# A change to a kernel

A Trainium2 kernel in raw Bass. Each change is traced through the code before it is run; then its result is given, and at the end why.

## The inputs

From the reference program:

~~~python
kernel_name = 'mk_decoder_preln_d1_seqx_r4_9a8624'
~~~

The reference program's inputs, by name, type and shape:

~~~text
x: float32 [8, 512, 256]
ctx_1024: float32 [8, 64, 256]
itok_BxS_8_8191: int32 [8, 512]
itok_BxS2_1_8191: int32 [8, 64]
mask_BxSxS2_if1: int32 [8, 512, 64]
L0_attn_Wq: float32 [256, 256]
L0_attn_Wk: float32 [256, 256]
L0_attn_Wv: float32 [256, 256]
L0_attn_Wf: float32 [256, 256]
L0_attn_g_norm_w: float32 [64]
L0_attn_Wo: float32 [256, 256]
L0_xattn_W_q: float32 [256, 256]
L0_xattn_W_k: float32 [256, 256]
L0_xattn_W_v: float32 [256, 256]
L0_xattn_W_o: float32 [256, 256]
L0_ffn_Wr: float32 [256, 8]
L0_ffn_W1: float32 [8, 256, 1024]
L0_ffn_W3: float32 [8, 256, 1024]
L0_ffn_W2: float32 [8, 1024, 256]
~~~

## The kernel

This version passes the check below. Parts that the changes do not touch are left out, as marked.

~~~python
from contextlib import ExitStack
import concourse.bass as bass
import numpy as np
from concourse import mybir
ALU = mybir.AluOpType
ACT = mybir.ActivationFunctionType
AX = mybir.AxisListType
F32 = mybir.dt.float32
I32 = mybir.dt.int32
U32 = mybir.dt.uint32
F32R = mybir.dt.float32r
BF16 = mybir.dt.bfloat16
P = 128
B, T, D = 8, 512, 256
NCH = B * T // P
CPB = T // P
KT = D // P
H, M = 4, 64
PAIRS1 = H // 2
GATE_NORM = 8.0
EPS = 1e-5
XH, XD, KL = 16, 16, 64
HPT = P // XD
PAIRS = XH // 2
VW = 2 * XD + 2
XSCALE = 1.0 / 4.0
HIDDEN = 1.0e38
E, F, TOPK = 8, 1024, 2
CAP = -(-B * T * TOPK * 5 // (4 * E))
SLOTS = E * CAP
GS = 256
GPE = CAP // GS
NG = E * GPE
GPL = 2 * GPE
FT = F // P
CLAMP = 10000.0
X2_LAG = 3
LAGS = 4
PARTS = 3
ONES_AT = KL
PLACES_AT = KL + PARTS
BIAS_ROWS = KL + PARTS + PARTS * PARTS
ROW = D + 2
# ... lines 44 to 49 stand in the diff
                  xwq_t, xwk_t, xwv_t, xwo_t, wr, w1, w3, w2, out):
    key_dram = nc.dram_tensor("key_biases", (3, B * XH, KL), BF16, kind="Internal").ap()
    query_dram = nc.dram_tensor("query_places", (NCH, PARTS * PARTS, P), BF16, kind="Internal").ap()
    xe_dram = nc.dram_tensor("expert_rows", (SLOTS, ROW), F32, kind="Internal").ap()
    ctx = ExitStack()
    with ctx:
        def sb(name, shape, dt=F32):
            return ctx.enter_context(nc.sbuf_tensor(name, shape, dt))
        def sem(name):
            return ctx.enter_context(nc.semaphore(name))
        ident = sb("ident", [P, P])
        half = sb("half", [P, P])
        neg_half = sb("neg_half", [P, 4])
        idle_v, idle_g = sb("idle_v", [P, 1]), sb("idle_g", [P, 3])
        before_experts = ExitStack()
        def setup(name, shape, dt=F32):
            return before_experts.enter_context(nc.sbuf_tensor(name, shape, dt))
        slope_of, slope = setup("slope_of", [P, B, XH]), setup("slope", [P, 1])
        kp_i = setup("kp_i", [P, KL], I32)
        kp, kp_top, kb = setup("kp", [P, KL]), setup("kp_top", [P, 1]), setup("kb", [P, PARTS, KL])
        kb_part = setup("kb_part", [P, PARTS, KL], BF16)
        sl, sl_part = setup("sl", [P, PARTS, XH]), setup("sl_part", [P, PARTS, XH], BF16)
        sl_wide = setup("sl_wide", [P, PARTS, XH, KL], BF16)
        qp_i, qp = setup("qp_i", [P, NCH], I32), setup("qp", [P, NCH])
        qp_row = setup("qp_row", [P, PARTS, P])
        qp_part = setup("qp_part", [P, PARTS, P], BF16)
        before_experts.close()
        raw_of = {m: sb(f"raw{m}", [P, 2, 4 * D]) for m in (1, 2, 0)}
        raw = [raw_of[m] for m in range(3)]
        w_even = [[sb(f"w{m}_even_{part}", [P, 2, 4 * D], F32R) for part in ("hi", "lo")] for m in range(3)]
# ... lines 80 to 85 left out
        before = part1("before", [P, P], BF16)
# ... lines 87 to 91 left out
        expert_no = part1("expert_no", [P, E])
# ... lines 93 to 97 left out
        wr_s = part1("wr_s", [P, KT, E])
# ... lines 99 to 148 left out
        r_lg, top, top_i = part1("r_lg", [P, E]), part1("top", [P, 8]), part1("top_i", [P, 8], U32)
        top_f = part1("top_f", [P, 2])
        hot = part1("hot", [P, 2, E])
        both = part1("both", [P, E], BF16)
        taken = part1("taken", [P, E])
        place = part1("place", [P, E])
        place_h = part1("place_h", [P, 2, E])
# ... lines 156 to 161 left out
        w_odd = [[sb(f"w{m}_odd_{part}", [P, 2, 4 * D], F32R) for part in ("hi", "lo")] for m in range(3)]
        w_s = [w_even, w_odd]
        xe = sb("xe", [P, 2, 2, ROW])
        about = sb("about", [P, 2, 2, 2])
        token = [[sb(f"token{i}{a}", [P, 1], U32) for a in range(2)] for i in range(2)]
        xe_t = [sb(f"xe_t_{part}", [P, 2, KT, GS], F32R) for part in ("hi", "lo")]
        h_a, h_f = sb("h_a", [P, 2, GS]), sb("h_f", [P, 2, GS])
        h_t = [sb(f"h_t_{part}", [P, 2, FT, GS], F32R) for part in ("hi", "lo")]
        y_s = sb("y_s", [P, 2, 2, D])
        banks = ctx.enter_context(nc.psum_tensor("banks", [P, 8 * 512], F32))
        bank = [banks[:, i * 512:(i + 1) * 512] for i in range(8)]
# ... lines 173 to 182 left out
        tile = {t: bank[i][:, :] for i, turn in enumerate(turns) for t, _ in turn}
        KEYS_AT = ("x_cols", "read")
        VALUES_AT = ("values", "p_cols", "x_cols", "read")
# ... lines 186 to 226 left out
        w_hi_ok, w_lo_ok, xe_hi_ok, h_hi_ok, h_lo_ok = sems("w_hi_ok w_lo_ok xe_hi_ok h_hi_ok h_lo_ok")
        xe_landed = [sem(f"xe_landed{i}") for i in range(2)]
        xet_mm, xet_ok, up_mm, silu_ok, gated_ok, dn_mm, y_ok = sems("xet_mm xet_ok up_mm silu_ok gated_ok dn_mm y_ok")
        about_ok, added, held = sem("about_ok"), sem("added"), sem("held")
        x2_stored = [sem(f"x2_stored{i}") for i in range(2)]
        spare_stored = sem("spare_stored")
        def over_chunks(step, behind=None):
            def at(b, c):
                def run(lag, work):
                    n = b * CPB + c - lag
                    if 0 <= n < NCH:
                        work(n, (c - lag) % CPB, b + (c - lag) // CPB)
                return run
            for s in range(NCH):
                step(at(s // CPB, s % CPB))
            for c in range(LAGS):
                step(at(B, c))
                if behind is not None:
                    behind(c)
        def bank_left(pe, name, n):
            turn = next(t for t in turns if name in [x for x, _ in t])
            i = [x for x, _ in turn].index(name)
            lag = turn[i][1]
            for j, (other, other_lag) in enumerate(turn):
                m = n + lag - other_lag - (1 if j >= i else 0)
                if isinstance(n, int):
                    m = min(m, NCH - 1)
                    if m >= 0:
# ... lines 255 to 268 stand in the diff
                return e + 1, (g - 1) * 2 + (f == 6)
            return None
        def later(n, k):
            return not isinstance(n, int) or n >= k
        def is_last(n, last):
            return isinstance(n, int) and n == last
        CONSTS = 11 + XH
        W_LOADS = 7 + B
        CHUNK_CONSTS = 9
        x_rows = x.rearrange("b (c p) d -> (b c p) d", p=P)
        mask_rows = mask.rearrange("b t k -> (b t) k")
        block = ctx.enter_context(nc.Block())
        @block.sync
        def _(sp):
            def feat(w):
                return w.rearrange("(k p) n -> p k n", p=P)
            def load_x(n, c):
                sp.dma_start(xin[:, c, :], x_rows[bass.ds(n * P, P), :]).then_inc(x_landed[c], 16)
            load_x(0, 0)
            for j, w, landed in ((2, wv, vf_landed), (3, wf, vf_landed), (0, wq, qk_landed), (1, wk, qk_landed)):
                sp.dma_start(w_in[:, :, j * D:(j + 1) * D], feat(w)).then_inc(landed, 16)
            sp.dma_start(ctx_s[:, :, :], feat(ctx_t)).then_inc(ctx_landed, 16)
            for j, w in ((1, xwk_t), (2, xwv_t)):
                sp.dma_start(xw[:, j, :, :], feat(w)).then_inc(ctx_landed, 16)
            sp.dma_start(wo_raw[:, :, :], feat(wo)).then_inc(w_landed, 16)
            gcol = gnorm.rearrange("(m a) -> m a", a=1)
            sp.dma_start(gn[0:M, :], gcol).then_inc(w_landed, 16)
            sp.dma_start(gn[M:2 * M, :], gcol).then_inc(w_landed, 16)
# ... lines 297 to 309 left out
            def load_expert(e):
                for m, (w, tiles) in enumerate(((w1, KT), (w3, KT), (w2, FT))):
# ... lines 312 to 341 left out
            def step(b, c, x_on=True):
                s = b * CPB + c
                if x_on:
                    nxt = (c + 1) % 4
                    if later(s, 3):
                        sp.wait_ge(x1_ok, s - 2)
                    sp.dma_start(xin[:, nxt, :], x_rows[bass.ds((s + 1) * P, P), :]).then_inc(x_landed[nxt], 16)
                if later(s, 2):
                    sp.wait_ge(hid_ok, s - 1)
                sp.dma_start(mask_i[:, c % 2, :], mask_rows[bass.ds(s * P, P), :]).then_inc(mask_landed[c % 2], 16)
                if later(s, 2):
                    load_places(s - 1)
                if c == 1 and later(b, 1):
                    load_key_rows(b)
                if later(s, X2_LAG):
                    store_x2(s - X2_LAG, (c - X2_LAG) % 2)
            for c in range(2 * CPB):
                step(c // CPB, c % CPB)
                if c == 0:
                    key_biases()
                if c < 4:
                    empty_rows(c)
            sp.wait_ge(ctx_mm, 1 + B // 2)
            sp.wait_ge(sl_landed, 16 * PARTS)
            load_expert(0)
            for s in range(2 * CPB, NCH):
                step(s // CPB, s % CPB, s < NCH - 1)
            load_places(NCH - 1)
            for n in range(NCH - X2_LAG, NCH):
                store_x2(n, n % 2)
            def load_group(g, par):
                sp.dma_start(xe[:, par, :, :], xe_dram[bass.ds(g * GS, GS), :].rearrange("(a p) d -> p a d", p=P))\
                  .then_inc(xe_landed[par], 16)
            for i in range(4):
                sp.wait_ge(sent[i], 16 * NCH // 2)
            for g in range(2):
                load_group(g, g)
            def group(d, j):
                g, par = d * GPL + j, j % 2
                if not isinstance(g, int) or g + 2 < NG:
                    sp.wait_ge(xet_mm, g + 1)
                    sp.wait_ge(about_ok, g + 1)
                    load_group(g + 2, par)
                if j % GPE == 0 and not (isinstance(d, int) and 2 * d + j // GPE == E - 1):
# ... lines 386 to 392 stand in the diff
            pool.wait_ge(consts_made, 1)
            pool.iota(empty[:, D:D + 1], [[0, 1]], base=SPARE, channel_multiplier=1,
                      allow_small_or_imprecise_dtypes=True).then_inc(consts_made, 1)
            pool.iota(token_no[:, :], [[P, NCH]], base=0, channel_multiplier=1,
                      allow_small_or_imprecise_dtypes=True).then_inc(consts_made, 1)
            def hold(i):
                return pool.tensor_tensor(idle_g[:, i:i + 1], half[:, 0:1], half[:, 0:1], ALU.add)
            def power(n, var, rstd, ready, done, used):
                if later(n, 1):
                    pool.wait_ge(used, n)
                pool.wait_ge(ready, n + 1)
                pool.tensor_tensor(rstd[:, :], var[:, :], neg_half[:, 0:var.shape[1]], ALU.pow).then_inc(done, 1)
            def f_power(n, c, b):
                power(n, f_var, f_rstd, f_vared, f_rstded, f_normed)
            pool.memset(ident[:, :], 0.0).then_inc(chunk_consts, 1)
            pool.memset(ones[:, :], 1.0).then_inc(chunk_consts, 1)
            pool.memset(half[:, :], 0.5).then_inc(chunk_consts, 1)
            pool.memset(neg_half[:, :], -0.5).then_inc(chunk_consts, 1)
            pool.memset(taken[:, :], 0.0).then_inc(chunk_consts, 1)
            pool.iota(expert_no[:, :], [[1, E]], base=0, channel_multiplier=0,
                      allow_small_or_imprecise_dtypes=True).then_inc(chunk_consts, 1)
            pool.wait_ge(chunk_consts, 3)
            pool.affine_select(out=ident[:, :], in_=ident[:, :], compare_op=ALU.not_equal, fill=1.0,
                               base=0, pattern=[[-1, P]], channel_multiplier=1).then_inc(chunk_consts, 1)
            pool.affine_select(out=tri_half[:, :], in_=half[:, :], compare_op=ALU.is_ge, fill=-0.5,
                               base=0, pattern=[[1, P]], channel_multiplier=-1).then_inc(chunk_consts, 1)
            pool.affine_select(out=causal[:, :], in_=ones[:, :], compare_op=ALU.is_ge, fill=0.0,
                               base=0, pattern=[[1, P]], channel_multiplier=-1).then_inc(chunk_consts, 1)
# ... lines 421 to 446 left out
            for j in range(PARTS):
                if j == 0:
                    pool.tensor_scalar(sl[:, 0, :], slopes[:, :], -1.0, None, ALU.mult).then_inc(sl_step, 1)
# ... lines 450 to 462 left out
            def keys(n, c, b):
                if c == 0:
# ... lines 465 to 468 left out
                    for h in range(KT):
                        pool.tensor_tensor(
# ... lines 471 to 474 left out
                            ALU.mult).then_inc(kbd_ok, 1)
# ... lines 476 to 484 left out
            def hidden_keys(n, c, b):
# ... lines 486 to 488 left out
                hold(2)
                pool.tensor_scalar(hid[:, :], mask_i[:, c % 2, :], 0.0, -HIDDEN, ALU.is_equal, ALU.mult)\
                    .then_inc(hid_ok, 1)
            def send_rows(n, c, b):
                par = c % 2
                if not later(n, 1):
                    pool.wait_ge(zeros_sent, 64)
                pool.wait_ge(slots_ok, n + 1)
                hold(0)
                for k in range(2):
                    pool.indirect_dma_start(
                        out=xe_dram, out_offset=bass.IndirectOffsetOnAxis(ap=send[:, par, k:k + 1], axis=0),
                        in_=r_xn[:, par, k, :], in_offset=None, bounds_check=SLOTS - 1, oob_is_err=False)\
                        .then_inc(sent[2 * par + k], 16)
            def f_power_later(n, c, b):
                if later(n, 1):
                    f_power(n, c, b)
            def step(run):
                run(0, f_power_later)
                run(2, values)
                run(1, head_power)
                run(4, send_rows)
                run(1, keys)
                run(3, r_power)
                run(1, hidden_keys)
                run(1, x_power)
            over_chunks(step)
            for i in range(2):
# ... lines 517 to 524 stand in the diff
                    hold(1).then_inc(held, 1)
                    pool.indirect_dma_start(
                        out=out, out_offset=bass.IndirectOffsetOnAxis(ap=token[par][a][:, :], axis=0),
# ... lines 528 to 534 stand in the diff
            act.preload_act_table_set("natural_log_exp_and_others")
            act.wait_ge(chunk_consts, CHUNK_CONSTS)
            def evacuate(n, dst, src, ready, used, done, amount=1.0):
                if later(n, 1):
                    act.wait_ge(used, n)
                act.wait_ge(ready, n + 1)
                act.activation(dst, src, ACT.Copy, scale=amount).then_inc(done, 1)
            def two(t):
                return t.rearrange("p (k t) -> p k t", k=2)
            def f_columns(n, c, b):
                evacuate(n, f_xnt[:, :, :], two(tile["f_cols"][:, 0:D]), f_cols_mm, qk_mm, f_cols_ok)
            def x_columns(n, c, b):
                evacuate(n, x_xnt[:, :, :], two(tile["x_cols"][:, 0:D]), x_cols_mm, xq_mm, x_cols_ok)
                if later(n, 1):
                    act.wait_ge(xs_mm, n)
                else:
                    act.wait_ge(consts_step, CONSTS)
                act.activation(query_rows[0:KL, :], tile["x_cols"][0:KL, D:D + P], ACT.Copy).then_inc(query_rows_ok, 1)
            def r_columns(n, c, b):
                evacuate(n, r_xnt[:, :, :], two(tile["r_cols"][:, 0:D]), r_cols_mm, rlg_mm, r_cols_ok)
            def x_queries(n, c, b):
                evacuate(n, xq_t[:, :, :], two(tile["xq"][:, 0:D]), xq_mm, xs_mm, xq_ok, XSCALE)
            def o_columns(n, c, b):
                evacuate(n, o_t[:, :, :], two(tile["o_cols"][:, 0:D]), o_mm, y_mm, o_ok)
            def xo_columns(n, c, b):
                evacuate(n, xo_t[:, :, :], two(tile["xo_cols"][:, 0:D]), xot_mm, xy_mm, xot_ok)
            def ks_columns(n, c, b):
                if later(n, 1):
# ... lines 563 to 566 left out
            def e_columns(n, c, b):
# ... lines 568 to 570 left out
                for k in range(2):
                    last = act.activation(e_t[:, 4 * k:4 * k + 4, :],
                                          tile[f"e_cols{k}"].rearrange("p (k t) -> p k t", k=4), ACT.Copy)
                last.then_inc(et_ok, 1)
            def context_keys(n, c, b):
                if not later(n, 1):
                    act.wait_ge(ctx_mm, 1)
                    for k in range(KT):
                        last = act.activation(k_all[:, k, :], tile[KEYS_AT[k]], ACT.Copy)
                    last.then_inc(k_made, 1)
# ... lines 581 to 642 left out
            def step(run):
                run(0, f_columns)
                run(3, xo_columns)
                run(0, f_absolute)
                run(4, router_exp)
                run(0, qk_sigmoid)
                run(0, one_minus)
                run(0, gates)
                run(1, o_columns)
                run(2, x_exp)
                run(0, ks_columns)
                run(0, context_keys)
                run(2, e_columns)
                run(1, x_columns)
                run(0, softmax_exp)
                run(3, r_columns)
                run(0, p_columns)
                run(1, x_queries)
                run(0, squares)
            def split_weights(e, par, piece):
                m, i = piece // 2, piece % 2
                act.wait_ge(raw_landed[m], e * 16 + 16)
                act.activation(w_s[par][m][0][:, i, :], raw[m][:, i, :], ACT.Copy).then_inc(w_hi_ok, 1)
            def behind(c):
                if c < 3:
                    for piece in (2 * c, 2 * c + 1):
                        split_weights(0, 0, piece)
            over_chunks(step, behind)
            def columns(g, par):
                act.wait_ge(xet_mm, g + 1)
                if later(g, 2):
                    act.wait_ge(up_mm, (g - 1) * FT)
                act.activation(xe_t[0][:, par, :, :].rearrange("p k t -> p (k t)"), bank[0][:, :], ACT.Copy)\
                   .then_inc(xe_hi_ok, 1)
# ... lines 677 to 683 stand in the diff
                g, par = d * GPL + j, j % 2
                for f in range(FT):
                    n = g * FT + f
                    act.wait_ge(up_mm, n + 1)
                    if later(n, 2):
                        act.wait_ge(gated_ok, n - 1)
                    act.activation(h_a[:, f % 2, :], bank[2 + f % 4][:, 0:GS], ACT.Silu).then_inc(silu_ok, 1)
                    if f:
                        hidden_high(g, par, f - 1)
                    if f == 1 and not is_last(g, NG - 1):
                        columns(g + 1, 1 - par)
# ... lines 695 to 704 stand in the diff
            for t in (*hk, *hv):
                dve.memset(t[:, :, :], 0.0).then_inc(halves_zeroed, 1)
            def hold():
                dve.memset(idle_v[:, :], 0.0)
            def statistics(n, src, st, mv, var, step_s, vared_s, rstded_s):
                dve.bn_stats(st[:, :], src).then_inc(step_s, 1)
                dve.wait_ge(step_s, 2 * n + 1)
                hold()
                dve.bn_aggr(mv[:, :], st[:, :]).then_inc(step_s, 1)
                dve.wait_ge(step_s, 2 * n + 2)
                if later(n, 1):
                    dve.wait_ge(rstded_s, n)
                dve.tensor_scalar(var[:, :], mv[:, 1:2], EPS, None, ALU.add).then_inc(vared_s, 1)
            def norm(n, src, dst, mv, rstd, rstded_s, normed_s):
                dve.wait_ge(rstded_s, n + 1)
                dve.tensor_scalar(dst, src, mv[:, 0:1], rstd[:, 0:1], ALU.subtract, ALU.mult).then_inc(normed_s, 1)
            def wide(t, n):
                return t.rearrange("p (h a) -> p h a", a=1).to_broadcast([P, t.shape[1], n])
            def heads(t):
                return t.rearrange("p (h m) -> p h m", h=H)
            def two(t):
                return t.rearrange("p (k t) -> p k t", k=2)
            causal_h = causal[:, :].rearrange("p (a b t) -> p a b t", a=1, b=1).to_broadcast([P, 2, 2, P])
            def double_context():
                dve.wait_ge(ctx_landed, 48)
                for k in range(KT):
                    dve.tensor_copy(ctx2[:, k, :, :, :],
                                    ctx_s[:, k, :].rearrange("p (b a k) -> p b a k", b=B, a=1).to_broadcast([P, B, 2, KL]))\
                       .then_inc(ctx_doubled, 1)
                dve.wait_ge(consts_step, CONSTS)
            def context_values(part):
                for b in range(part * B // 4, (part + 1) * B // 4):
                    dve.wait_ge(ctx_mm, 2 + b // 2)
                    dve.tensor_tensor(
# ... lines 739 to 741 left out
                        ALU.mult).then_inc(v_made, 1)
# ... lines 743 to 745 left out
            def small_tables():
                dve.wait_ge(w_landed, W_LOADS * 16)
                for k in range(KT):
                    dve.tensor_scalar(wo_s[:, k, :], wo_raw[:, k, :], gn[:, 0:1], None, ALU.mult).then_inc(small_made, 1)
# ... lines 750 to 756 left out
                dve.tensor_scalar(kb[:, 0, :], kp[:, :], kp_top[:, 0:1], slope[:, 0:1], ALU.subtract, ALU.mult).then_inc(kb_step, 1)
# ... lines 758 to 788 left out
            def queries_keys(n, c, b):
# ... lines 790 to 793 left out
                dve.tensor_tensor(q_t[:, c % 2, :, :], two(tile["qk"][:, 0:D]), two(qk_s[:, 0:D]), ALU.mult)
                dve.tensor_tensor(k_s[:, c % 2, :], tile["qk"][:, D:2 * D], qk_s[:, D:2 * D], ALU.mult).then_inc(qk_ok, 1)
            def slot_values(n, c, b):
# ... lines 797 to 801 left out
                dve.scalar_tensor_tensor(out=s_s[:, c % 2, :], in0=one_less[:, :], scalar=1.0, in1=down[:, :],
                                         op0=ALU.subtract, op1=ALU.mult, reverse0=True).then_inc(s_ok, 1)
            def start_states(n, c, b):
# ... lines 805 to 812 left out
                else:
                    for i in range(2):
                        own = (slice(M * i, M * i + M), slice(0, 2), slice(M * i, M * i + M))
                        dve.tensor_tensor(hk[c % 2][own], zk[own], two(decay[:, :])[own], ALU.mult)
                        last = dve.tensor_tensor(
                            hv[c % 2][own], zv[own],
                            two(tile["decay_cols"][:, 0:D])[M * i:M * i + M, :, 0:1].to_broadcast([M, 2, M]), ALU.mult)
                    last.then_inc(h_ok, 1)
# ... lines 821 to 825 left out
            def causal_scores(n, c, b):
# ... lines 827 to 829 left out
                dve.tensor_tensor(a_s[:, :, :].rearrange("p (m i) t -> p i m t", i=2), two_banks, causal_h, ALU.mult)\
                   .then_inc(a_ok, 1)
            def slot_logits(n, c, b):
                dve.wait_ge(logits_mm, n + 1)
                dve.wait_ge(gates_ok, n + 1)
                dve.tensor_tensor(lg[:, :, :], heads(tile["logits"][:, 0:D]), heads(up[:, c % 2, :]), ALU.mult).then_inc(lg_ok, 1)
# ... lines 836 to 841 left out
            def gate_probs(n, c, b):
# ... lines 843 to 845 left out
                dve.tensor_tensor(b_p[:, :], b_e[:, :, :].rearrange("p h m -> p (h m)"), up[:, c % 2, :], ALU.mult)\
# ... lines 847 to 852 left out
            def causal_mix(n, c, b):
# ... lines 854 to 856 left out
                dve.tensor_tensor(bt_s[:, :, :].rearrange("p (m i) t -> p i m t", i=2), two_banks, causal_h, ALU.mult)\
                   .then_inc(mix_ok, 1)
            def head_squares(n, c, b):
# ... lines 860 to 863 left out
                dve.tensor_tensor(b_t1[:, :], b_ss[:, :], b_rec[:, :], ALU.mult).then_inc(rms_step, 1)
            def head_squares2(n, c, b):
                dve.wait_ge(rms_step, 3 * n + 2)
                dve.tensor_tensor(b_t2[:, :], b_t1[:, :], b_rec[:, :], ALU.mult).then_inc(rms_step, 1)
# ... lines 868 to 870 left out
                dve.tensor_scalar(b_ms[:, :], b_t2[:, :], 1.0 / M, EPS, ALU.mult, ALU.add).then_inc(ms_ok, 1)
            def head_weights(n, c, b):
                dve.wait_ge(rms_ok, n + 1)
                dve.tensor_tensor(b_w[:, :], b_rms[:, :], b_rec[:, :], ALU.mult).then_inc(bw_ok, 1)
            def head_outputs(n, c, b):
# ... lines 876 to 878 left out
                dve.tensor_tensor(b_o[:, :, :], heads(tile["read"][:, 0:D]), wide(b_w[:, :], M), ALU.mult)\
# ... lines 880 to 905 left out
            def x_outputs(n, c, b):
# ... lines 907 to 909 left out
                dve.tensor_tensor(
# ... lines 911 to 914 left out
                    ALU.mult).then_inc(xo_ok, 1)
# ... lines 916 to 935 left out
            def top_two(n, c, b):
                dve.wait_ge(rlg_mm, n + 1)
                dve.tensor_scalar(r_lg[:, :], tile["r_logits"][:, 0:E], -CLAMP, CLAMP, ALU.max, ALU.min)\
# ... lines 939 to 957 left out
            def places(n, c, b):
# ... lines 959 to 961 left out
                dve.tensor_tensor(place[:, :], tile["counts"][:, 0:E], taken[:, :], ALU.add).then_inc(place_ok, 1)
                dve.wait_ge(place_ok, n + 1)
                dve.tensor_tensor(taken[:, :], tile["counts"][:, E:2 * E], taken[:, :], ALU.add).then_inc(taken_ok, 1)
                dve.tensor_tensor(place_h[:, :, :], hot[:, :, :],
                                  place[:, :].rearrange("p (a e) -> p a e", a=1).to_broadcast([P, 2, E]),
                                  ALU.mult).then_inc(route_step, 1)
                dve.tensor_scalar(base[:, :], top_f[:, :], float(CAP), None, ALU.mult).then_inc(route_step, 1)
# ... lines 969 to 975 left out
                dve.tensor_scalar(off_f[:, :], pos[:, :], float(CAP), SKIPPED, ALU.is_ge, ALU.mult)\
# ... lines 977 to 980 left out
                dve.tensor_tensor(r_xn[:, c % 2, 1, D + 1:ROW], r_p[:, :], r_e[:, :], ALU.mult)
# ... lines 982 to 991 left out
            def sum_and_values(n, c, b):
                softmax_sum(n, c, b)
                if not later(n, 1):
                    for part in (2, 3):
                        context_values(part)
# ... lines 997 to 1004 left out
            def step(run):
                run(0, f_statistics)
                run(0, f_norm_and_context)
                run(1, end_states)
                run(1, head_squares)
                run(1, head_squares2)
                run(2, x_maximum)
                run(1, head_weights)
                run(1, head_outputs)
                run(2, x_less)
                run(4, top_two)
                run(0, log_gates)
                run(4, places)
                run(0, queries_keys)
                run(0, slot_values)
                run(3, residual2)
                run(0, states_and_values)
                run(3, r_statistics)
                run(1, residual1)
                run(1, x_statistics)
                run(0, scores_and_context)
                run(1, x_norm)
                run(3, r_norm)
                run(0, slot_logits)
                run(0, gate_probs)
                run(0, sum_and_values)
                run(2, x_denominators)
                run(2, x_outputs)
                run(0, mix_and_tables)
            def split_weights(e, par, piece):
                m, i = piece // 2, piece % 2
                dve.wait_ge(w_hi_ok, e * PIECES + piece + 1)
                hi, lo = w_s[par][m]
                dve.tensor_tensor(lo[:, i, :], raw[m][:, i, :], hi[:, i, :], ALU.subtract).then_inc(w_lo_ok, 1)
            def behind(c):
                if c < 3:
                    for piece in (2 * c, 2 * c + 1):
                        split_weights(0, 0, piece)
            over_chunks(step, behind)
            def columns(g, par):
                dve.wait_ge(xe_hi_ok, g + 1)
                if later(g, 2):
                    dve.wait_ge(up_mm, (g - 1) * FT)
                hi, lo = (t[:, par, :, :].rearrange("p k t -> p (k t)") for t in xe_t)
                dve.tensor_tensor(lo, bank[0][:, :], hi, ALU.subtract).then_inc(xet_ok, 1)
            def gated(g, par, f):
                n = g * FT + f
                dve.wait_ge(silu_ok, n + 1)
                if later(n, 2):
                    dve.wait_ge(h_lo_ok, n - 1)
                dve.tensor_tensor(h_f[:, f % 2, :], bank[2 + f % 4][:, GS:2 * GS], h_a[:, f % 2, :], ALU.mult)\
                   .then_inc(gated_ok, 1)
# ... lines 1057 to 1079 stand in the diff
            for g in range(2):
                read_about(g, g)
            def group(d, j):
                g, par = d * GPL + j, j % 2
                for f in range(FT):
# ... lines 1085 to 1101 stand in the diff
            def flip(dst, tiles, done):
                for i, t in enumerate(tiles):
                    last = pe.transpose(dst[0:t.shape[1], i * P:(i + 1) * P], t, ident[:, :])
                last.then_inc(done, 1)
            def product(dst, pairs):
                for i, (lhs, rhs) in enumerate(pairs):
                    last = pe.matmul(dst, lhs, rhs, start=(i == 0), stop=(i == len(pairs) - 1))
                return last
            def halves(t):
                return [t[:, k * P:(k + 1) * P] for k in range(2)]
            def context_keys():
                pe.wait_ge(ctx_landed, 48)
                for m in range(KT):
                    last = product(tile[KEYS_AT[m]],
                                   [(xw[:, 1, k, m * P:(m + 1) * P], ctx_s[:, k, :]) for k in range(KT)])
                last.then_inc(ctx_mm, 1)
                pe.wait_ge(ctx_doubled, KT)
            def context_values(part):
                for b in range(part * B // 4, (part + 1) * B // 4):
                    last = product(tile[VALUES_AT[b // 2]][:, b % 2 * D:(b % 2 + 1) * D], [
                        (ctx2[:, k, b, :, :].rearrange("p a k -> p (a k)"), xw[:, 2, k, :]) for k in range(KT)])
                last.then_inc(ctx_mm, 1)
            def query_positions():
                pe.wait_ge(w_landed, W_LOADS * 16)
                pe.wait_ge(qp_step, 1)
                pe.wait_ge(v_made, 2 * B)
                pe.transpose(tile["xy"][0:NCH, 0:P], qp[:, :], ident[:, :]).then_inc(qp_mm, 1)
            pe.wait_ge(chunk_consts, CHUNK_CONSTS)
# ... lines 1130 to 1163 left out
            def sum_states(n, c, b):
# ... lines 1165 to 1168 left out
                for a, (keys, rows) in enumerate(((k_s, s_s), (s_s, v_s))):
                    for h in range(H):
                        i, cols = h % 2, slice(h * M, (h + 1) * M)
                        last = product(tile["sums"][M * i:M * i + M, a * D + h * M:a * D + (h + 1) * M],
                                       [(keys[:, c % 2, cols], rows[:, c % 2, cols])])
                last.then_inc(sums_mm, 1)
            def by_pair(names, keys, queries):
                for m in range(PAIRS1):
                    for i in range(2):
                        rows = slice(M * i, M * i + M)
                        last = product(tile[names[i]][:, m * P:(m + 1) * P], [(keys[rows, m, :], queries[rows, m, :])])
                return last
# ... lines 1181 to 1185 left out
            def with_states(dst, queries, states, weights, rows, weights_ok, n):
                for m in range(PAIRS1):
# ... lines 1188 to 1190 left out
                    for h in (2 * m, 2 * m + 1):
                        cols = slice(h * M, (h + 1) * M)
                        last = pe.matmul(dst[:, cols], weights[:, h, :], rows[:, cols], start=False, stop=(h % 2 == 1))
                return last
            def logits(n, c, b):
                pe.wait_ge(h_ok, n + 1)
                bank_left(pe, "logits", n)
                last = with_states(tile["logits"], q_t[:, c % 2, :, :], hk[c % 2], a_s, s_s[:, c % 2, :], a_ok, n)
                last.then_inc(logits_mm, 1)
# ... lines 1200 to 1210 left out
            def read_out(n, c, b):
                pe.wait_ge(p_ok, n + 1)
                bank_left(pe, "read", n)
                last = with_states(tile["read"], p_t, hv[c % 2], bt_s, v_s[:, c % 2, :], mix_ok, n)
                last.then_inc(read_mm, 1)
# ... lines 1216 to 1232 left out
            def x_queries(n, c, b):
                pe.wait_ge(x_cols_ok, n + 1)
                bank_left(pe, "xq", n)
                for m in range(2):
                    last = product(tile["xq"][:, m * P:(m + 1) * P],
                                   [(xw[:, 0, k, m * P:(m + 1) * P], x_xnt[:, k, :]) for k in range(KT)])
                last.then_inc(xq_mm, 1)
            def x_scores(n, c, b):
# ... lines 1241 to 1252 left out
                for k in range(KT):
                    for i in range(2):
                        rows = slice(P // 2 * i, P // 2 * (i + 1))
                        last = pe.matmul(tile[f"x_scores{i}"][:, k * D:(k + 1) * D], xq_t[rows, k, :],
                                         k_bd[rows, k, :, :].rearrange("p h k -> p (h k)"), start=False, stop=(k == KT - 1))
                last.then_inc(xs_mm, 1)
            def e_columns(n, c, b):
                pe.wait_ge(ex_ok, n + 1)
                for k in range(2):
                    bank_left(pe, f"e_cols{k}", n)
                    for j in range(4):
                        at = 8 * (j // 2) + 4 * k + 2 * (j % 2)
                        pair = ex[:, at:at + 2, :].rearrange("p h k -> p (h k)")
                        last = pe.transpose(tile[f"e_cols{k}"][:, j * P:(j + 1) * P], pair, ident[:, :])
                last.then_inc(et_mm, 1)
            def values(n, c, b):
# ... lines 1269 to 1271 left out
                for j in range(PAIRS):
                    last = product(tile["values"][:, j * VW:(j + 1) * VW], [(e_t[:, j, :], v_bd[:, j, :])])
                last.then_inc(av_mm, 1)
# ... lines 1275 to 1286 left out
            def r_logits(n, c, b):
                pe.wait_ge(r_cols_ok, n + 1)
                bank_left(pe, "r_logits", n)
                product(tile["r_logits"][:, 0:E], [(r_xnt[:, k, :], wr_s[:, k, :]) for k in range(KT)]).then_inc(rlg_mm, 1)
            def counts(n, c, b):
                pe.wait_ge(both_ok, n + 1)
                bank_left(pe, "counts", n)
                product(tile["counts"][:, 0:E], [(before[:, :], both[:, :])])
                product(tile["counts"][:, E:2 * E], [(all_b[:, :], both[:, :])]).then_inc(cnt_mm, 1)
# ... lines 1296 to 1316 left out
            def step(run):
                run(2, x_scores)
                run(0, f_columns)
                run(4, r_logits)
                run(3, xo_columns)
                run(0, project_vf)
                run(0, project_qk_and_context)
                run(1, o_columns)
                run(4, counts)
                run(0, sum_gates)
                run(3, x_project_o)
                run(0, decay_columns)
                run(0, ks_columns)
                run(1, project_o)
                run(0, scores_and_values)
                run(2, e_columns)
                run(0, logits_and_values)
                run(1, x_columns)
                run(2, values)
                run(3, r_columns)
                run(0, p_columns)
                run(1, x_queries)
                run(0, mix)
                run(0, sum_states)
                run(0, read_and_positions)
            over_chunks(step)
            def columns(g, par):
                pe.wait_ge(xe_landed[par], (g - par) * 8 + 16)
                if later(g, 1):
                    pe.wait_ge(xet_ok, g)
# ... lines 1347 to 1356 stand in the diff
                    to = bank[2 + f % 4]
                    for m in range(2):
                        last = split_product(to[:, m * GS:(m + 1) * GS], [
                            ([w[m][part][:, k, f * P:(f + 1) * P] for part in range(2)],
                             [xe_t[part][:, par, k, :] for part in range(2)]) for k in range(KT)])
                    last.then_inc(up_mm, 1)
            def results(d, j):
                g, par, w = d * GPL + j, j % 2, w_s[(j // GPE) % 2][2]
# ... lines 1365 to 1388 stand in the diff
           L0_ffn_Wr, L0_ffn_W1, L0_ffn_W3, L0_ffn_W2):
    import concourse.bacc as bacc
    from concourse.bass_utils import run_bass_kernel_spmd
    laid_out = {
        "x": x, "qpos": itok_BxS_8_8191.reshape(NCH, P).T, "kpos": itok_BxS2_1_8191, "mask": mask_BxSxS2_if1,
        "ctx_t": ctx_1024.reshape(B * KL, D).T, "wq": L0_attn_Wq, "wk": L0_attn_Wk, "wv": L0_attn_Wv,
        "wf": L0_attn_Wf, "gnorm": L0_attn_g_norm_w, "wo": L0_attn_Wo, "xwq_t": L0_xattn_W_q.T,
        "xwk_t": L0_xattn_W_k.T, "xwv_t": L0_xattn_W_v.T, "xwo_t": L0_xattn_W_o.T, "wr": L0_ffn_Wr,
        "w1": L0_ffn_W1, "w3": L0_ffn_W3, "w2": L0_ffn_W2,
    }
    nc = bacc.Bacc("TRN2", target_bir_lowering=False, num_devices=1)
    arrays, args = {}, []
    for name, a in laid_out.items():
        a = np.ascontiguousarray(a)
        arrays[f"in_{name}"] = a
        args.append(nc.dram_tensor(f"in_{name}", a.shape, mybir.dt.from_np(a.dtype), kind="ExternalInput").ap())
    args.append(nc.dram_tensor("out_dram", (B * T + P, D), F32, kind="ExternalOutput").ap())
    decoder_layer(nc, *args)
    return run_bass_kernel_spmd(nc, [arrays], core_ids=[0]).results[0]["out_dram"][:B * T].reshape(B, T, D)
~~~

## The check

Each version is built for the chip and then run in the instruction-level simulator with its race detector on. The run must end, and the outputs must be finite and agree with the reference within bounds. A version can fail by a data race, a semaphore race, a deadlock, NaN or inf, wrong values, a read of memory that it has not written, or a refusal by the build. The simulator fills memory that was never written with NaN and refuses most reads of bytes that still belong to an earlier tile. The race detector takes semaphore waits and drains, with what follows from them, as order. Queue order serves between TensorE's matmuls and transposes, except in the row-tile case below; on another engine it does not order a compute instruction's write after an earlier compute instruction's read, whatever the distance. It also counts as data races, when nothing orders them, two engines on one PSUM bank and 32-partition quadrant, reads included; two matmuls from different row tiles of one tiling mode into one bank and quadrant; and two Pool instructions in which different Q7 cores both read or both write the same 16 partitions, the cores being counted from each operand's start partition. A wait on an engine's compute instruction covers its earlier compute instructions. Most reads of SBUF or PSUM bytes last written under another tensor's name are refused, padding included.

## Change 1, to the kernel above

~~~diff
--- before.py
+++ after.py
@@ -44,6 +44,7 @@
 SPARE = B * T
 ROUTE_STEPS = 11
 PIECES = 6
+RESULTS_AT = 3
 SLOPE = [float(v) for v in np.float32(2.0 ** (-8.0 / XH)) ** np.arange(1, XH + 1, dtype=np.float32)]
 SKIPPED = float(4 * SLOTS)
 def decoder_layer(nc, x, qpos, kpos, mask, ctx_t, wq, wk, wv, wf, gnorm, wo,
@@ -255,14 +256,10 @@
                         pe.wait_ge(left[other], m + 1)
                 elif j == (i - 1) % len(turn):
                     pe.wait_ge(left[other], m + 1)
-        def over_groups(eng, step):
-            for j in range(GPL):
-                step(0, j)
-            with eng.Fori(1, E // 2 - 1) as d:
+        def over_groups(step):
+            for d in range(E // 2):
                 for j in range(GPL):
                     step(d, j)
-            for j in range(GPL):
-                step(E // 2 - 1, j)
         def splits(d, j, f):
             e, g = 2 * d + j // GPE, j % GPE
             if g in (1, 2, 3) and f in (3, 6) and not is_last(e, E - 1):
@@ -386,7 +383,7 @@
                     e = 2 * d + j // GPE
                     sp.wait_ge(w_lo_ok, (e + 1) * PIECES)
                     load_expert(e + 1)
-            over_groups(sp, group)
+            over_groups(group)
         @block.gpsimd
         def _(pool):
             pool.memset(empty[:, :], 0.0).then_inc(consts_made, 1)
@@ -517,8 +514,8 @@
                 pool.wait_ge(x2_stored[i], 16 * NCH // 2)
             pool.wait_ge(spare_stored, 16)
             def add_rows(g, par):
-                pool.wait_ge(y_ok, g + 1)
                 for a in range(2):
+                    pool.wait_ge(y_ok, 2 * g + a + 1)
                     if a or later(g, 1):
                         pool.wait_ge(added, g * 32 + a * 16)
                         pool.wait_ge(held, g * 2 + a)
@@ -528,7 +525,7 @@
                         in_=y_s[:, par, a, :], in_offset=None, compute_op=ALU.add).then_inc(added, 16)
             def group(d, j):
                 add_rows(d * GPL + j, j % 2)
-            over_groups(pool, group)
+            over_groups(group)
             pool.wait_ge(added, NG * 32)
         @block.scalar
         def _(act):
@@ -677,7 +674,7 @@
             def hidden_high(g, par, f):
                 act.wait_ge(gated_ok, g * FT + f + 1)
                 if f == 0 and later(g, 2):
-                    act.wait_ge(dn_mm, g - 1)
+                    act.wait_ge(dn_mm, 2 * (g - 1))
                 act.activation(h_t[0][:, par, f, :], h_f[:, f % 2, :], ACT.Copy).then_inc(h_hi_ok, 1)
             columns(0, 0)
             def group(d, j):
@@ -695,10 +692,10 @@
                     if splits(d, j, f):
                         e, piece = splits(d, j, f)
                         if piece == 0 and later(g, GPE):
-                            act.wait_ge(dn_mm, g - 1)
+                            act.wait_ge(dn_mm, 2 * (g - 1))
                         split_weights(e, 1 - j // GPE, piece)
                 hidden_high(g, par, FT - 1)
-            over_groups(act, group)
+            over_groups(group)
         @block.vector
         def _(dve):
             dve.memset(tile["sums"], 0.0)
@@ -1057,23 +1054,22 @@
             def hidden_low(g, par, f):
                 dve.wait_ge(h_hi_ok, g * FT + f + 1)
                 if f == 0 and later(g, 2):
-                    dve.wait_ge(dn_mm, g - 1)
+                    dve.wait_ge(dn_mm, 2 * (g - 1))
                 dve.tensor_tensor(h_t[1][:, par, f, :], h_f[:, f % 2, :], h_t[0][:, par, f, :], ALU.subtract)\
                    .then_inc(h_lo_ok, 1)
             def results(g, par):
-                dve.wait_ge(dn_mm, g + 1)
                 if later(g, 2):
                     dve.wait_ge(added, (g - 1) * 32)
                 dve.wait_ge(about_ok, g + 1)
                 for a in range(2):
                     dve.tensor_copy(token[par][a][:, :], about[:, par, a, 0:1])
                 for a in range(2):
-                    last = dve.tensor_scalar(y_s[:, par, a, :], bank[6 + par][:, a * D:(a + 1) * D],
-                                             about[:, par, a, 1:2], None, ALU.mult)
-                last.then_inc(y_ok, 1)
+                    dve.wait_ge(dn_mm, 2 * g + a + 1)
+                    dve.tensor_scalar(y_s[:, par, a, :], bank[6 + a][:, 0:D],
+                                      about[:, par, a, 1:2], None, ALU.mult).then_inc(y_ok, 1)
             def read_about(g, par):
                 if later(g, 2):
-                    dve.wait_ge(y_ok, g - 1)
+                    dve.wait_ge(y_ok, 2 * (g - 1))
                 dve.wait_ge(xe_landed[par], (g - par) * 8 + 16)
                 dve.tensor_copy(about[:, par, :, :], xe[:, par, :, D:ROW]).then_inc(about_ok, 1)
             columns(0, 0)
@@ -1085,17 +1081,17 @@
                     gated(g, par, f)
                     if f:
                         hidden_low(g, par, f - 1)
+                    if f == RESULTS_AT - 1 and later(g, 1):
+                        results(g - 1, 1 - par)
+                        if not is_last(g, NG - 1):
+                            read_about(g + 1, 1 - par)
                     if f == 2 and not is_last(g, NG - 1):
                         columns(g + 1, 1 - par)
                     if splits(d, j, f):
                         e, piece = splits(d, j, f)
                         split_weights(e, 1 - j // GPE, piece)
                 hidden_low(g, par, FT - 1)
-                if later(g, 1):
-                    results(g - 1, 1 - par)
-                    if not is_last(g, NG - 1):
-                        read_about(g + 1, 1 - par)
-            over_groups(dve, group)
+            over_groups(group)
             results(NG - 1, 1)
         @block.tensor
         def _(pe):
@@ -1347,10 +1343,10 @@
                 flip(bank[0], [xe[:, par, a, k * P:(k + 1) * P] for k in range(KT) for a in range(2)], xet_mm)
             def split_product(dst, pairs):
                 return product(dst, [(lhs[i], rhs[k]) for lhs, rhs in pairs for i, k in ((0, 0), (0, 1), (1, 0))])
-            def hidden(g, j):
+            def hidden(g, j, some):
                 par, w = j % 2, w_s[j // GPE]
                 pe.wait_ge(xet_ok, g + 1)
-                for f in range(FT):
+                for f in some:
                     n = g * FT + f
                     if later(n, 4):
                         pe.wait_ge(gated_ok, n - 3)
@@ -1365,24 +1361,26 @@
                 pe.wait_ge(h_lo_ok, g * FT + FT)
                 if j % GPE == 0:
                     pe.wait_ge(w_lo_ok, (2 * d + j // GPE + 1) * PIECES)
-                if later(g, 2):
-                    pe.wait_ge(y_ok, g - 1)
                 for a in range(2):
-                    last = split_product(bank[6 + par][:, a * D:(a + 1) * D], [
+                    if later(g, 1):
+                        pe.wait_ge(y_ok, 2 * (g - 1) + a + 1)
+                    split_product(bank[6 + a][:, 0:D], [
                         ([h_t[part][:, par, f, a * P:(a + 1) * P] for part in range(2)],
-                         [w[part][:, f // 4, (f % 4) * D:(f % 4 + 1) * D] for part in range(2)]) for f in range(FT)])
-                last.then_inc(dn_mm, 1)
+                         [w[part][:, f // 4, (f % 4) * D:(f % 4 + 1) * D] for part in range(2)]) for f in range(FT)])\
+                        .then_inc(dn_mm, 1)
             def group(d, j):
                 g = d * GPL + j
+                if j % GPE == 0:
+                    pe.wait_ge(w_lo_ok, (2 * d + j // GPE) * PIECES + 4)
+                hidden(g, j, range(0, 1))
                 if not is_last(g, NG - 1):
                     columns(g + 1, 1 - j % 2)
-                if j % GPE == 0:
-                    pe.wait_ge(w_lo_ok, (2 * d + j // GPE) * PIECES + 4)
-                hidden(g, j)
+                hidden(g, j, range(1, RESULTS_AT))
                 if later(g, 1):
-                    results(d, j - 1)
+                    results((g - 1) // GPL, (g - 1) % GPL)
+                hidden(g, j, range(RESULTS_AT, FT))
             columns(0, 0)
-            over_groups(pe, group)
+            over_groups(group)
             results(E // 2 - 1, GPL - 1)
 def kernel(x, ctx_1024, itok_BxS_8_8191, itok_BxS2_1_8191, mask_BxSxS2_if1, L0_attn_Wq, L0_attn_Wk, L0_attn_Wv,
            L0_attn_Wf, L0_attn_g_norm_w, L0_attn_Wo, L0_xattn_W_q, L0_xattn_W_k, L0_xattn_W_v, L0_xattn_W_o,
~~~

### Trace

1. Hunks in order.
- H1: adds `RESULTS_AT = 3`.
- H2: `over_groups` loses `Fori`; d, g become Python ints on all engines.
- H3: SP call only.
- H4, H5: Pool waits `y_ok >= 2g+a+1` per half a.
- H6, H7: ACT waits `dn_mm >= 2(g-1)`.
- H8: DVE `hidden_low` waits `dn_mm >= 2(g-1)`; `results` reads `bank[6 + a][:, 0:D]`, one `dn_mm` wait and one `y_ok` increment per half; `read_about` waits `y_ok >= 2(g-1)`.
- H9: DVE `results(g-1)` and `read_about(g+1)` move to f == 2, ahead of `columns(g+1)`.
- H10, H11: PE `hidden` takes an f range; `results` writes `bank[6 + a]`, waits `y_ok`, increments `dn_mm` per half; order becomes hidden 0, columns(g+1), hidden 1..2, results(g-1), hidden 3..7.

2. Constants. CAP = 4096·2·5/32 = 1280, GPE = 5, GPL = 10, NG = 40, FT = 8. After group G both `dn_mm` and `y_ok` stand at 2G+2; both end at 80. Old `g - 1` meant group g-2 complete; 2(g-1) = 2(g-2)+2 means the same. H6, H7, H8 agree.

3. Index change. At g = 10, old `results(1, -1)`: g = 9, par = 1, (-1 // 5) % 2 = 1. New `results(0, 9)`: g = 9, par 1, set 1. The wait `j % GPE == 0` fires for j = 0, 5 in both forms. `is_last` and `later` now see ints everywhere; at g = 39 `columns(40)` is skipped on PE, ACT and DVE alike, and SP's `g + 2 < NG` stops at load 39.

4. Banks 6 and 7. Can PE overwrite `bank[6 + a]` for group G while DVE reads G-1? `pe.wait_ge(y_ok, 2 * (g - 1) + a + 1)`: G = 1, a = 0 needs 1, the DVE read of group 0 half 0; G = 39, a = 1 needs 78, group 38 half 1. DVE reads after `dn_mm >= 2g+a+1`, which rides on the last matmul of that bank's group. The halves are in different banks, so PE writing bank 7 while DVE reads bank 6 is no collision under the Trainium skill's "PSUM — Partial Sum Buffer", which ties collisions to one bank and quadrant. Each group opens with `start=(i == 0)` alone in its bank. For G = 0 PE first waits `h_lo_ok >= 8`, which follows all chunk work of DVE and, through `h_hi_ok`, of ACT; bank 7 is free then.

5. Deadlock in the steady state, g = 1. PE: up(1,0) needs `xet_ok >= 2` (DVE columns(1) in group 0) and `gated_ok >= 5`. columns(2) needs `xet_ok >= 2` and `xe_landed[0] >= 32`. SP issues load 2 after `xet_mm >= 1`, `about_ok >= 1` (prologue). up(1,1..2) need `gated_ok` 6, 7. results(0) needs `h_lo_ok >= 8`, the end of DVE group 0. DVE at f = 2: gated(1,2) needs silu of n = 10, available after up(1,2); ACT's columns(2) at f = 1 needs `xet_mm >= 3`, issued before up(1,1). DVE results(0) then waits `dn_mm` 1, 2, which PE gives without further DVE work. up(1,3) needs `gated_ok >= 8`. No cycle.

6. Is load g+1 issued in time for PE columns(g+1) in group g? SP group(g-1) needs `about_ok >= g`, from read_about(g-1) in DVE group g-2 at f = 2. Middle trip g = 20: read_about(19) in group 18 waits `y_ok >= 36`, raised by results(17) just before it, and load 19. Closed.

7. SP at expert borders. At g = 5 (e = 1) SP waits `w_lo_ok >= 12`; pieces 6..11 are split in groups 1, 2, 3 at f = 3, 6. They need loads 2..4 only, already issued. At g = 0 it needs 6, from `behind`. SP issues load 7 before that wait. No stall turns into a cycle.

8. Pool chain. add_rows(G, a) waits `y_ok >= 2G+a+1`. It reads `token[par][a]`, copied by DVE before the `tensor_scalar` that raises this value; a wait covers earlier instructions of that engine. It reads `y_s[:, par, a, :]`, written by that instruction. DVE results(G) rewrites `token`, `y_s` of parity par after `added >= (g-1)*32`, that is groups up to G-2. Can that value be met by the wrong DMAs? Each DMA is issued only after `added >= g*32 + a*16`, so one is in flight. Does Pool now run closer to a DVE wait on `added`? DVE results(G) waits 32(G-1), and the next increment comes from DMA (G-1, 0), which Pool issues after itself seeing 32(G-1). The count is unambiguous. The end value 40·32 is untouched.

9. `about`. read_about(G+2) overwrites `about[:, par]` after `y_ok >= 2(G+1)`, both scalar reads of G, and with them the earlier token copies. results(G) reads after `about_ok >= G+1`. `xe[par]` reload waits `xet_mm` and `about_ok` as printed.

10. Bank 0 and `xe_t`. PE columns(g+1) waits `xet_ok >= g+1`: DVE columns(g) done, which followed `xe_hi_ok`. ACT and DVE write `xe_t[1-par]` after `up_mm >= g*FT`, all ups of g-1. The transposes of columns(g+1) now sit between up groups, in bank 0, while ups use banks 2..5, each m group closed before. All are full 128-row operands, so PE queue order serves.

11. `h_t`. PE results(g-1) reads `h_t[1-par]` after `h_lo_ok >= g*FT`, which also covers the high halves via `h_hi_ok`. Writers of `h_t[par]` for group g wait only at f = 0 for `dn_mm >= 2(g-1)`, raised in PE group g-1; later f follow that wait on the same queue.

12. Weights. Splits for expert e+1 write `w_s[1 - j // GPE]`, last used by expert e-1. g = 6, f = 3, piece 0: ACT waits `dn_mm >= 10`, results(4), the last group of expert 0, issued in PE group 5. All of expert 0's ups precede it on PE. DVE's low half waits `w_hi_ok`, so inherits it. At g = 1 `later(g, GPE)` skips the wait; `w_odd` has no earlier expert user, and what it overlays is in left-out lines. At g = 5 up(5,0) waits `w_lo_ok >= 10`, results(5) `>= 12`. Closed.

13. DVE neighbours. `hidden_low`, token copies, the PSUM-source `tensor_scalar` with one SBUF pointer, `read_about`, `columns`: all start at partition 0 and share no unordered bytes. Operands are legal; no tensor is added. Pool's indirect DMA sits behind `hold(1)`, and the check lists no race for Pool's shared-port use.

14. Tail. PE `results(3, 9)`: G = 39 waits `h_lo_ok >= 320`, `y_ok` 77, 78, raised by DVE results(38) in group 39 at f = 2. DVE `results(39, 1)` waits `added >= 1216`, `about_ok >= 40` (read_about(39) in group 38), `dn_mm` 79, 80. Pool ends at 1280. Semaphore peaks equal those of the looped version apart from the doubled pair at 80. Unrolling adds about 40·104 PE instructions; the Trainium skill gives no limit this would cross.

15. Forecast. No fault found in the printed lines. The riskiest new access is the reuse of `bank[6 + a]` one group apart, closed by `pe.wait_ge(y_ok, 2 * (g - 1) + a + 1)` and `dve.wait_ge(dn_mm, 2 * g + a + 1)`. The version should pass.

Verdict before the run: it passes the check (chance of passing: 87 in 100).

### Result

The version passed the check. It also gave the right result on a Trainium2 chip.

## Why change 1 passed

A near version failed with a data race:

~~~text
PsumBankConflict: PSUM bank conflict (core 0): DVE READ(banks) and the earlier PE WRITE(banks) both use PSUM bank 6, partitions 0-31, and nothing orders them: the earlier instruction is PE instruction #3144 and engine DVE is only synchronized with PE instructions through #3125.
Prior Instruction I-20656 :  PE Matmult out=[dt.float32@banks_set+3328:[[4096, 128], [1, 256]]] in=[dt.float32r@w2_even_hi_set+1536:[[2048, 128], [1, 256]], dt.float32r@h_t_hi_set+1664:[[4096, 128], [1, 128]]] start_tensor_calc=False stop_tensor_calc=False tile_size=(128, 128) tile_position=(0, 0) 
[cut]
~~~

From that version to this one:

~~~diff
--- before.py
+++ after.py
@@ -1066,5 +1066,5 @@
                 for a in range(2):
                     dve.wait_ge(dn_mm, 2 * g + a + 1)
-                    dve.tensor_scalar(y_s[:, par, a, :], bank[6 + par][:, a * D:(a + 1) * D],
+                    dve.tensor_scalar(y_s[:, par, a, :], bank[6 + a][:, 0:D],
                                       about[:, par, a, 1:2], None, ALU.mult).then_inc(y_ok, 1)
             def read_about(g, par):
@@ -1362,8 +1362,8 @@
                 if j % GPE == 0:
                     pe.wait_ge(w_lo_ok, (2 * d + j // GPE + 1) * PIECES)
-                if later(g, 2):
-                    pe.wait_ge(y_ok, 2 * (g - 1))
                 for a in range(2):
-                    split_product(bank[6 + par][:, a * D:(a + 1) * D], [
+                    if later(g, 1):
+                        pe.wait_ge(y_ok, 2 * (g - 1) + a + 1)
+                    split_product(bank[6 + a][:, 0:D], [
                         ([h_t[part][:, par, f, a * P:(a + 1) * P] for part in range(2)],
                          [w[part][:, f // 4, (f % 4) * D:(f % 4 + 1) * D] for part in range(2)]) for f in range(FT)])\
~~~

The riskiest place is the down-projection output, now handed to DVE half by half. With `dn_mm` raised per half, `dve.wait_ge(dn_mm, 2 * g + a + 1)` for a = 0 covers only the first half's matmuls, so DVE reads half 0 while PE is still accumulating half 1. That is safe only because the halves lie in different banks: both engines use `bank[6 + a][:, 0:D]`. The near version kept `bank[6 + par][:, a * D:(a + 1) * D]`. Its message shows a PE write at `banks_set+3328`, which is 6·512 + 256, columns 256 to 511 of bank 6, so half 1; DVE was synchronized only through #3125, the write being #3144. The printed part of the message does not show the DVE instruction, but the count fixes it: the operands `h_t_hi_set+1664` (6·256 + 128) and `w2_even_hi_set+1536` make #3144 the hi-by-hi matmul of f = 6, the 19th of half 1, so #3125 is the last matmul of half 0 and the read is the half-0 `tensor_scalar`. The rule stands in the check and in the Trainium skill, "PSUM — Partial Sum Buffer": two engines on one bank and quadrant collide even at disjoint columns. The kernel before the change shared a bank too, but raised `dn_mm` once, after both halves. Each bank now returns after one group, and `pe.wait_ge(y_ok, 2 * (g - 1) + a + 1)` holds PE until DVE has read that half of group g-1; no run without a `y_ok` wait here is shown.

The trace in hindsight. Step 4 decided it: separate banks per half, plus the per-half `y_ok` and `dn_mm` waits. Step 14's "about 40·104 PE instructions" is false: `split_product` issues three matmuls per pair, so a group has 8·12 up, 2·24 down and 4 transposes, 148, about 40·148 in all. Of these unrolling adds only 10·148, since the looped version already wrote out 30 groups: d = 0, the loop body and the last d. Step 12's `w_odd` overlay rested on left-out lines. The pass settles this in the simulator, and shows that the unrolled program builds.

To carry over. When a completion semaphore on a PSUM result is split so that a reader starts on one part while TensorE writes the next, check that the parts lie in different banks or quadrants, not merely different columns. Then recount the wait that returns each bank to TensorE at its new reuse distance.
